# A change to a kernel

A Trainium2 kernel in raw Bass. Each change is traced through the code before it is run; then its result is given, and at the end why.

## The inputs

From the reference program:

~~~python
kernel_name = 'mk_prb_d2_jaxref_r8_9daaf6'
~~~

The reference program's inputs, by name, type and shape:

~~~text
L0_attn_encodings: float32 [8, 512, 128]
L0_attn_attn_w: float32 [384, 128]
L0_attn_attn_b: float32 [384]
L0_attn_out_w: float32 [128, 128]
L0_attn_out_b: float32 [128]
L0_ffn_w_fc: float32 [512, 128]
L0_ffn_b_fc: float32 [512]
L0_ffn_w_proj: float32 [128, 512]
L0_ffn_b_proj: float32 [128]
L1_attn_Wq: float32 [128, 128]
L1_attn_Wkv: float32 [256, 128]
L1_attn_Wo: float32 [128, 128]
L1_ffn_Wg: float32 [8, 128, 512]
L1_ffn_Wu: float32 [8, 128, 512]
L1_ffn_Wd: float32 [8, 512, 128]
~~~

## The kernel

This version passes the check below. Parts that the changes do not touch are left out, as marked.

~~~python
from contextlib import ExitStack
import numpy as np
import concourse.bass as bass
from concourse import mybir
F32 = mybir.dt.float32
F32R = mybir.dt.float32r
BF16 = mybir.dt.bfloat16
U32 = mybir.dt.uint32
ALU = mybir.AluOpType
ACT = mybir.ActivationFunctionType
AX = mybir.AxisListType
B, N, D = 8, 512, 128
HEADS, HD = 16, 8
P = 128
NT = N // P
PAIRS = HEADS // 2
STEPS = PAIRS * B
FFN = 512
NC = FFN // P
EXPERTS = 8
QBLK = 32
PARTS = 3
STACK = PARTS * PARTS * HD
MSTACK = 2 * 2 * HD
# ... lines 25 to 55 stand in the diff
    def inc(self, ins):
        self.n += 1
        return ins.then_inc(self.sem, 1)
    def ready(self):
        hold(self.eng, self.sem, self.base + self.n)
def build(nc, x, wq0, wk0, wv0, bq0, bk0, bv0, wo0, bo0, w_fc, b_fc, w_proj, b_proj,
          wq1, wk1, wv1, wo1, wg, wu, wd, out):
    q_d = nc.dram_tensor("q_parts_d", [STEPS + AHEAD, PARTS, PAIR_ROWS, N], BF16, kind="Internal").ap()
    k_d = nc.dram_tensor("k_parts_d", [STEPS + AHEAD, len(K_SLOTS), PAIR_ROWS, N], BF16, kind="Internal").ap()
    v_d = nc.dram_tensor("v_d", [STEPS, P, PV_COLS], F32, kind="Internal").ap()
    x1_d = nc.dram_tensor("x1_d", [B, P, NT * D], F32, kind="Internal").ap()
    fb_d = nc.dram_tensor("fc_bias_parts_d", [PARTS, FFN], BF16, kind="Internal").ap()
    with ExitStack() as keep:
        def sb(name, shape, dt, stack=keep):
# ... lines 70 to 76 stand in the diff
            xs = sb("xs", [P, B * N], F32, early)
            project(nc, 0, xs, xT, ident, identb, attn, banks, q_d, k_d, v_d, x1_d, fb_d,
                    (wq0, wk0, wv0, bq0, bk0, bv0), None, (x, w_fc, b_fc, w_proj, b_proj, bo0))
            attend(nc, 0, xT, None, None, identb, ident, attn, banks, q_d, k_d, v_d)
            project(nc, 1, xs, xT, ident, identb, attn, banks, q_d, k_d, v_d, x1_d, fb_d,
                    (wq1, wk1, wv1, None, None, None), wo0, None)
        acc = sb("acc", [P, B * N], F32)
        attend(nc, 1, xT, acc, (wg, wu, wd), identb, ident, attn, banks, q_d, k_d, v_d)
        finish(nc, acc, ident, attn, banks, x1_d, wo1, out)
def project(nc, layer, xs, xT, ident, identb, attn, banks, q_d, k_d, v_d, x1_d, fb_d, w, wo_in, ffn):
    wq_in, wk_in, wv_in, bq_in, bk_in, bv_in = w
    scale = float(HD) ** -0.5
    first = layer == 0
    with ExitStack() as ctx:
        L = f"p{layer}_"
        def sb(name, shape, dt=F32):
            return ctx.enter_context(nc.sbuf_tensor(L + name, shape, dt))
        def sem(name):
            return ctx.enter_context(nc.semaphore(L + name))
# ... lines 96 to 105 left out
        w_in, x_in = sem("w_in"), sem("x_in")
        setup = sem("setup")
        var_ready, rstd_ready, xn_ready = sem("var_ready"), sem("rstd_ready"), sem("xn_ready")
        tr_ready, xnT_ready, qkv_ready = sem("tr_ready"), sem("xnT_ready"), sem("qkv_ready")
        qk32_ready, v_ready = sem("qk32_ready"), sem("v_ready")
        hi_ready, rest_ready, mid_ready, lo_ready = sem("hi_ready"), sem("rest_ready"), sem("mid_ready"), sem("lo_ready")
        parts_out, v_out, end_out = sem("parts_out"), sem("v_out"), sem("end_out")
        dve_step, pool_step = sem("dve_step"), sem("pool_step")
        T_bank, Q_bank, K_bank, V_bank = banks[0:4]
        if first:
# ... lines 116 to 121 left out
            ones = sb("ones", [PARTS, P])
# ... lines 123 to 130 left out
            bias_split, bias_out, bias_in = sem("bias_split"), sem("bias_out"), sem("bias_in")
            magic_ready, shifted_ready, quant_ready = sem("magic_ready"), sem("shifted_ready"), sem("quant_ready")
            qT_ready, qT_copied = sem("qT_ready"), sem("qT_copied")
            h_ready, gelu_ready, y_ready, y_added = sem("h_ready"), sem("gelu_ready"), sem("y_ready"), sem("y_added")
            H_banks, QT_bank, Y_bank = banks[4:6], banks[6], banks[7]
            QT = QT_bank[:, 0:N // 2].bitcast(BF16)
            NQ = 1 + NT
            WQ = 2
        else:
            wo = sb("wo", [P, D])
            at, atT = sb("at", [P, NT, D]), sb("atT", [P, N])
            at_ready, atr_ready, atT_ready, ao_ready = sem("at_ready"), sem("atr_ready"), sem("atT_ready"), sem("ao_ready")
            x1_ready, x1_out = sem("x1_ready"), sem("x1_out")
            hi_x_ready, lo_x_ready = sem("hi_x_ready"), sem("lo_x_ready")
# ... lines 145 to 149 left out
        def _(sp):
# ... lines 151 to 156 left out
            if first:
                sp.dma_start(bq[:, :], bq_in).then_inc(w_in, 16)
                sp.dma_start(bk[:, :], bk_in).then_inc(w_in, 16)
                sp.dma_start(bv[:, :], bv_in.to_broadcast([P, D])).then_inc(w_in, 16)
# ... lines 161 to 171 left out
                sp.wait_ge(setup, 4)
# ... lines 173 to 182 left out
            with sp.Fori(0, B) as b:
# ... lines 184 to 189 left out
                if not first:
                    hold(sp, x1_ready, b + 1)
                    sp.dma_start(x1_w[b], xs[:, bass.ts(b, N)]).then_inc(x1_out, 16)
            wait(sp, parts_out, STORES * B)
            wait(sp, v_out, 16 * B)
            if not first:
                wait(sp, x1_out, 16 * B)
        @block.gpsimd
        def _(pool):
            nc.gpsimd.memset(minus_half[:, :], -0.5).then_inc(setup, 1)
            if first:
                nc.gpsimd.memset(zeros[:, :], 0.0).then_inc(setup, 1)
                nc.gpsimd.memset(ident[:, :], 0.0).then_inc(pool_step, 1)
                pool.wait_ge(pool_step, 1)
                nc.gpsimd.affine_select(out=ident[:, :], in_=ident[:, :], compare_op=ALU.not_equal, fill=1.0,
                                        base=0, pattern=[[-1, P]], channel_multiplier=1).then_inc(setup, 1)
                pool.wait_ge(setup, 3)
                nc.gpsimd.tensor_copy(identb[:, :], ident[:, :]).then_inc(setup, 1)
# ... lines 208 to 216 left out
            with pool.Fori(0, B) as b:
# ... lines 218 to 228 left out
                if first:
                    for t in range(NT):
# ... lines 231 to 234 left out
                        buf = (t + 1) % 2
# ... lines 236 to 241 left out
        def _(dve):
# ... lines 243 to 279 left out
            before, per = steps.n, [0]
            def body(b):
                st = Steps(dve, dve_step, before + b * DVE_STEPS)
                x_b = xs[:, bass.ts(b, N)]
                if not first:
                    for t in range(NT):
                        ins = nc.vector.tensor_copy(at[:, t, :].rearrange("p (u c) -> p u c", u=PAIRS),
# ... lines 287 to 302 left out
                for t in range(NT):
                    ins = nc.vector.tensor_scalar(xn[:, t, :], xs[:, bass.ds(b * N + t * D, D)], mv[:, t, 0:1], rstd[:, t:t + 1],
# ... lines 305 to 318 left out
                for t in range(NT):
                    ins = nc.vector.tensor_tensor(vs[:, :, t, :], V_bank[:, bass.ts(t, D)].rearrange("p (u c) -> p u c", u=PAIRS),
                                                  bv[:, :].rearrange("p (u c) -> p u c", u=PAIRS), ALU.add)
                ins.then_inc(v_ready, 1)
                if first:
                    for t in range(NT):
                        n, buf = WQ + NQ * b + 1 + t, (t + 1) % 2
# ... lines 326 to 329 left out
                    nc.vector.tensor_tensor(x_b, Y_bank[:, :], x_b, ALU.add).then_inc(y_added, 1)
                per[0] = st.n
            DVE_STEPS = 2 * NT + 2 * (1 + NT) if first else 2 * NT
# ... lines 333 to 336 left out
        def _(act):
            if first:
                for n, dst in enumerate((wfc[:, :], wpj[:, :, :].rearrange("p c n -> p (c n)"))):
                    wait(act, qT_ready, n + 1)
                    nc.scalar.activation(dst, QT, ACT.Copy).then_inc(qT_copied, 1)
            with act.Fori(0, B) as b:
                if not first:
                    wait(act, atr_ready, b + 1)
                    wait(act, ao_ready, b)
                    nc.scalar.activation(atT[:, :], AT_bank[:, :], ACT.Copy).then_inc(atT_ready, 1)
# ... lines 347 to 350 left out
                nc.scalar.activation(xnT[:, :], T_bank[:, :], ACT.Copy).then_inc(xnT_ready, 1)
                if not first:
                    nc.scalar.activation(xT[0][:, bass.ts(b, N)], T_bank[:, :], ACT.Copy).then_inc(hi_x_ready, 1)
                else:
                    wait(act, qT_ready, WQ + NQ * b + 1)
                    wait(act, h_ready, NT * b)
                    nc.scalar.activation(xqT[:, :], QT, ACT.Copy).then_inc(qT_copied, 1)
                for i in range(2):
                    wait(act, qk32_ready, 2 * b + i + 1)
                    wait(act, parts_out, STORES * b)
                    nc.scalar.activation(parts[:, i, 0, :], qk32[:, i, :], ACT.Copy).then_inc(hi_ready, 1)
                if not first:
                    for i in range(2):
                        wait(act, rest_ready, 2 * b + i + 1)
                        nc.scalar.activation(parts[:, i, 1, :], rest[:, i, :], ACT.Copy).then_inc(mid_ready, 1)
                else:
                    def hT(t):
                        wait(act, qT_ready, WQ + NQ * b + 2 + t)
                        nc.scalar.activation(hqT[:, t % 2, :, :].rearrange("p c n -> p (c n)"), QT, ACT.Copy).then_inc(qT_copied, 1)
                    for t in range(NT):
                        buf = (t + 1) % 2
                        wait(act, h_ready, NT * b + t + 1)
                        wait(act, shifted_ready, WQ + NQ * b + (t if t >= 2 else t - 1))
                        nc.scalar.activation(gelu[:, buf, :], H_banks[t % 2][:, :], ACT.Gelu).then_inc(gelu_ready, 1)
                        if t == 1:
                            for i in range(2):
                                wait(act, rest_ready, 2 * b + i + 1)
                                nc.scalar.activation(parts[:, i, 1, :], rest[:, i, :], ACT.Copy).then_inc(mid_ready, 1)
# ... lines 379 to 382 left out
        def _(pe):
            def turn(n, buf):
                wait(pe, quant_ready, n + 1)
                wait(pe, qT_copied, n)
                for c in range(NC):
                    ins = nc.tensor.transpose(QT[:, bass.ts(c, P)], quant[:, buf, bass.ts(c, P)], identb[:, :])
                ins.then_inc(qT_ready, 1)
            if first:
                pe.wait_ge(setup, 4)
# ... lines 392 to 397 left out
            with pe.Fori(0, B) as b:
                if not first:
                    wait(pe, at_ready, b + 1)
                    for t in range(NT):
                        ins = nc.tensor.transpose(AT_bank[:, bass.ts(t, P)], at[:, t, :], ident[:, :])
                    ins.then_inc(atr_ready, 1)
                    wait(pe, atT_ready, b + 1)
                    for t in range(NT):
                        ins = nc.tensor.matmul(AO_bank[:, bass.ts(t, D)], atT[:, bass.ts(t, P)], wo[:, :], start=True, stop=True)
                    ins.then_inc(ao_ready, 1)
# ... lines 408 to 411 left out
                for t in range(NT):
                    ins = nc.tensor.transpose(T_bank[:, bass.ts(t, P)], xn[:, t, :], ident[:, :])
                ins.then_inc(tr_ready, 1)
# ... lines 415 to 419 left out
                for t in range(NT):
                    ins = nc.tensor.matmul(V_bank[:, bass.ts(t, D)], xnT[:, bass.ts(t, P)], wv[:, :], start=True, stop=True)
                ins.then_inc(qkv_ready, 1)
                if first:
# ... lines 424 to 430 left out
                    def proj(t):
# ... lines 432 to 434 left out
                        for c in range(NC):
                            ins = nc.tensor.matmul(y, hqT[:, t % 2, c, :], wpj[:, c, :], start=False, stop=c == NC - 1)
                        if t == NT - 1:
                            ins.then_inc(y_ready, 1)
# ... lines 439 to 445 left out
def attend(nc, layer, xT, acc, experts, identb, ident, attn, banks, q_d, k_d, v_d):
    moe = experts is not None
    with ExitStack() as ctx:
        L = f"a{layer}_"
        def sb(name, shape, dt=F32):
            return ctx.enter_context(nc.sbuf_tensor(L + name, shape, dt))
        def sem(name):
            return ctx.enter_context(nc.semaphore(L + name))
        qs, ks = sb("qs", [P, 2, 2, N], BF16), sb("ks", [P, 2, 2, N], BF16)
        qm, km = sb("qm", [P, 2, 2, N], BF16), sb("km", [P, 2, 2, N], BF16)
# ... lines 456 to 469 stand in the diff
        masked, V_ready, pv_done, O_copied = sem("masked"), sem("V_ready"), sem("pv_done"), sem("O_copied")
        oT_ready, oT_used = sem("oT_ready"), sem("oT_used")
        T_banks, pv_bank = banks[2:4], banks[4]
        MASKS = 3
        if moe:
            wg_in, wu_in, wd_in = experts
            wst = sb("wst", [P, 3, FFN])
            w_hi, w_lo = sb("w_hi", [P, 2, 3, FFN], F32R), sb("w_lo", [P, 2, 3, FFN], F32R)
            RH = 4
            h = sb("h", [P, RH, N])
            h_hi, h_lo = sb("h_hi", [P, RH, N], F32R), sb("h_lo", [P, RH, N], F32R)
            w_in, w_hi_ready, w_lo_ready = sem("w_in"), sem("w_hi_ready"), sem("w_lo_ready")
            g_ready, u_ready, tanh_ready, silu_ready, h_ready = (
                sem(n) for n in ("g_ready", "u_ready", "tanh_ready", "silu_ready", "h_ready"))
            h_hi_ready, h_lo_ready, acc_ready, acc_added = (sem(n) for n in ("h_hi_ready", "h_lo_ready", "acc_ready", "acc_added"))
# ... lines 485 to 491 stand in the diff
                    for k in range(2):
                        step(f, k, None, 0, None)
                return
            with eng.Fori(0, EXPERTS // 2) as u:
                for s in range(2):
                    for k in range(2):
                        step(u * B + s * (B // 2), k, k, s, u)
# ... lines 499 to 512 stand in the diff
            def load_k(dst, buf, i, n, slot, done):
                sp.dma_start(dst[0:n * n * HD, buf, :, :], windows(k_d[i, slot:slot + n + 1], n)).then_inc(done[buf], 16)
            def load_q(dst, buf, i, n, done):
                src = q_d[i, 0:n, :, :].rearrange("(o a) r t -> o (a r) t", o=1).to_broadcast([n, n * PAIR_ROWS, N])
                sp.dma_start(dst[0:n * n * HD, buf, :, :], src).then_inc(done[buf], 16)
            def load_whole(buf, i):
                load_q(qs, buf, i, PARTS, whole_in)
                load_k(ks, buf, i, PARTS, WHOLE_SLOT, whole_in)
# ... lines 521 to 548 stand in the diff
                    hold(sp, V_ready, i)
                    sp.dma_start(vin[:, :, :, :, :].rearrange("p k t h d -> p k (t h d)"),
                                 v_d[bass.ds(i, 2)].rearrange("k p c -> p k c")).then_inc(v_in, 16)
                hold(sp, T_ready, NU * i)
# ... lines 553 to 568 stand in the diff
        @block.gpsimd
        def _(pool):
            credit(pool, [V_ready, masked] + ([h_lo_ready, w_lo_ready] if moe else []))
            nc.gpsimd.memset(qm[:, :, :, :], 0.0).then_inc(setup, 1)
            nc.gpsimd.memset(km[:, :, :, :], 0.0).then_inc(setup, 1)
# ... lines 574 to 582 stand in the diff
            pool.wait_ge(V_set, 2)
            if moe:
                for n in range(RH):
                    nc.gpsimd.memset(h_hi[:, n, :].bitcast(F32), 0.0).then_inc(setup, 1)
                    nc.gpsimd.memset(h_lo[:, n, :].bitcast(F32), 0.0).then_inc(setup, 1)
                nc.gpsimd.memset(w_hi[:, 1, 2, :].bitcast(F32), 0.0).then_inc(setup, 1)
                nc.gpsimd.memset(w_lo[:, 1, 2, :].bitcast(F32), 0.0).then_inc(setup, 1)
                nc.gpsimd.memset(acc[:, :], 0.0).then_inc(setup, 1)
                pool.sem_inc(h_lo_ready, LAG)
            def keep_causal(part, blocks):
                nc.gpsimd.affine_select(out=part, in_=part, compare_op=ALU.is_ge, fill=0.0, base=0,
                                        pattern=[[0, blocks], [1, P]], channel_multiplier=-1).then_inc(masked, 1)
            def lo(f, n):
                hold(pool, h_hi_ready, UG * f + n + 1)
                nc.gpsimd.tensor_tensor(h_lo[:, n % RH, :], h[:, n % RH, :], h_hi[:, n % RH, :].bitcast(F32),
                                        ALU.subtract).then_inc(h_lo_ready, 1)
            def split(x, buf):
                for m in range(3):
                    hold(pool, w_hi_ready, 3 * x + m + 1)
                    nc.gpsimd.tensor_tensor(w_lo[:, buf, m, :], wst[:, m, :], w_hi[:, buf, m, :].bitcast(F32),
                                            ALU.subtract).then_inc(w_lo_ready, 1)
            def step(f, k, b, s, u):
# ... lines 605 to 607 left out
                if k == 0:
                    hold(pool, v_in, 16 * (f + 1))
                hold(pool, pv_done, i)
                nc.gpsimd.tensor_copy(V[:, k, :, :, 0:HD], vin[:, k, :, :, :]).then_inc(V_ready, 1)
                if moe:
                    lo(f, NC * k)
                hold(pool, exp_done, NU * i + 4)
                keep_causal(E[:, k, 0:4, 0:P], 4)
                keep_causal(E[:, k, 2:4, N - P:N], 2)
                if moe:
                    lo(f, NC * k + 1)
                hold(pool, exp_done, NU * i + 5)
                keep_causal(E[:, k, 4, :].rearrange("p (h q) -> p h q", h=2)[:, :, 0:P], 2)
                if moe:
                    lo(f, NC * k + 2)
                    lo(f, NC * k + 3)
            if moe:
                split(0, 0)
            all_steps(pool, step)
# ... lines 627 to 643 stand in the diff
                    wait(act, g_ready, UG * f + n + 1)
                    nc.scalar.activation(h[:, n % RH, :], g_bank[:, :], ACT.Tanh, scale=0.5).then_inc(tanh_ready, 1)
                def hi(n):
                    wait(act, h_ready, UG * f + n + 1)
                    nc.scalar.activation(h_hi[:, n % RH, :], h[:, n % RH, :], ACT.Copy).then_inc(h_hi_ready, 1)
# ... lines 649 to 658 stand in the diff
                    n = NC * k
                    tanh(n)
                    exp(0)
# ... lines 662 to 725 stand in the diff
            def add_acc(n, b):
                wait(dve, acc_ready, n + 1)
                a = acc[:, bass.ts(b, N)]
                nc.vector.scalar_tensor_tensor(a, d_bank[:, :], 0.5, a, ALU.mult, ALU.add).then_inc(acc_added, 1)
            st = Steps(dve, dve_step)
# ... lines 731 to 776 stand in the diff
                                           start=True, stop=True)
# ... lines 778 to 799 stand in the diff
                nc.tensor.matmul(d_bank[:, :], lo_w, h_hi[:, r, :], start=False, stop=False)
                ins = nc.tensor.matmul(d_bank[:, :], hi_w, h_lo[:, r, :], start=False, stop=last)
                if last:
                    ins.then_inc(acc_ready, 1)
            def step(f, k, b, s, u):
                i = 2 * f + k
# ... lines 806 to 835 stand in the diff
                        wait(pe, freed, UG * f + NC * k + n)
                        hi_w, lo_w = w_hi[:, s, m, bass.ts(n, P)], w_lo[:, s, m, bass.ts(n, P)]
                        nc.tensor.matmul(bank[:, :], hi_w, xh, start=True, stop=False)
                        nc.tensor.matmul(bank[:, :], lo_w, xh, start=False, stop=False)
                        nc.tensor.matmul(bank[:, :], hi_w, xl, start=False, stop=True).then_inc(ready, 1)
                def down_late(n):
                    m = n - LAG
                    wait(pe, h_lo_ready, LAG + UG * f + NC * k + m + 1)
                    if m == 0:
                        wait(pe, acc_added, i + 1)
                    before = m < 0 and isinstance(b, int) and b == 0
                    down(m % NC, m % NC, 1 - s if before else s, m == 0, m == -1)
                if moe:
# ... lines 849 to 890 stand in the diff
                for n in range(1, NC):
# ... lines 892 to 897 stand in the diff
            return ctx.enter_context(nc.sbuf_tensor("f_" + name, shape, dt))
        def sem(name):
            return ctx.enter_context(nc.semaphore("f_" + name))
        wo, x1 = sb("wo", [P, D]), sb("x1", [P, B * N])
        at, accs, atT = sb("at", [P, 2, NT, D]), sb("accs", [P, 2, N]), sb("atT", [P, 2, N])
        y = sb("y", [P, B * N])
        w_in, x1_in, at_ready, accs_ready, atr_ready = (sem(n) for n in ("w_in", "x1_in", "at_ready", "accs_ready", "atr_ready"))
        atT_ready, ao_ready, y_ready, y_out = (sem(n) for n in ("atT_ready", "ao_ready", "y_ready", "y_out"))
        block = ctx.enter_context(nc.Block())
        @block.sync
        def _(sp):
            credit(sp, [at_ready, accs_ready, atr_ready, atT_ready, ao_ready, y_ready])
            sp.dma_start(wo[:, :], wo_in).then_inc(w_in, 16)
            sp.dma_start(x1[:, :].rearrange("p (b n) -> p b n", b=B), x1_d.rearrange("b p n -> p b n")).then_inc(x1_in, 16)
            out_t = out.rearrange("b (t p) d -> b p t d", p=P)
            with sp.Fori(0, B) as b:
                hold(sp, y_ready, b + 1)
                sp.dma_start(out_t[b], y[:, bass.ts(b, N)].rearrange("p (t d) -> p t d", t=NT)).then_inc(y_out, 16)
            sp.wait_ge(y_out, 16 * B)
        @block.vector
        def _(dve):
            def gather(b, k):
                for t in range(NT):
                    ins = nc.vector.tensor_copy(at[:, k, t, :].rearrange("p (u c) -> p u c", u=PAIRS), heads_of(attn, b, t))
                ins.then_inc(at_ready, 1)
                nc.vector.tensor_copy(accs[:, k, :], acc[:, bass.ts(b, N)]).then_inc(accs_ready, 1)
            def add(b, k):
                wait(dve, ao_ready, b + 1)
                nc.vector.tensor_tensor(y[:, bass.ts(b, N)], banks[2 + k][:, :], x1[:, bass.ts(b, N)], ALU.add).then_inc(y_ready, 1)
# ... lines 927 to 936 left out
        def _(act):
            with act.Fori(0, B // 2) as i:
                for k in range(2):
                    wait(act, atr_ready, 2 * i + k + 1)
                    nc.scalar.activation(atT[:, k, :], banks[k][:, :], ACT.Copy).then_inc(atT_ready, 1)
        @block.tensor
        def _(pe):
            pe.wait_ge(w_in, 16)
            with pe.Fori(0, B // 2) as i:
                for k in range(2):
                    b = 2 * i + k
                    wait(pe, at_ready, b + 1)
                    for t in range(NT):
                        ins = nc.tensor.transpose(banks[k][:, bass.ts(t, P)], at[:, k, t, :], ident[:, :])
                    ins.then_inc(atr_ready, 1)
# ... lines 952 to 954 left out
                    for t in range(NT):
                        o = banks[2 + k][:, bass.ts(t, D)]
                        nc.tensor.matmul(o, atT[:, k, bass.ts(t, P)], wo[:, :], start=True, stop=False)
                        ins = nc.tensor.matmul(o, accs[:, k, bass.ts(t, P)], ident[:, :], start=False, stop=True)
                    ins.then_inc(ao_ready, 1)
# ... lines 960 to 984 left out
~~~

## The check

Each version is built for the chip and then run in the instruction-level simulator with its race detector on. The run must end, and the outputs must be finite and agree with the reference within bounds. A version can fail by a data race, a semaphore race, a deadlock, NaN or inf, wrong values, a read of memory that it has not written, or a refusal by the build. The simulator fills memory that was never written with NaN and refuses most reads of bytes that still belong to an earlier tile. The race detector takes semaphore waits and drains, with what follows from them, as order. Queue order serves between TensorE's matmuls and transposes, except in the row-tile case below; on another engine it does not order a compute instruction's write after an earlier compute instruction's read, whatever the distance. It also counts as data races, when nothing orders them, two engines on one PSUM bank and 32-partition quadrant, reads included; two matmuls from different row tiles of one tiling mode into one bank and quadrant; and two Pool instructions in which different Q7 cores both read or both write the same 16 partitions, the cores being counted from each operand's start partition. A wait on an engine's compute instruction covers its earlier compute instructions. Most reads of SBUF or PSUM bytes last written under another tensor's name are refused, padding included.

## Change 1, to the kernel above

~~~diff
--- before.py
+++ after.py
@@ -25,31 +25,33 @@
 AHEAD = 3
 K_SLOTS = (1, 0, 1, 2, 0, 1)
 WHOLE_SLOT, SHALLOW_SLOT = 1, 0
-MROW = 96
+MROW, MROWS = 96, 4
 NEG = -1.0e30
 LN_EPS = 1e-5
 DEN_EPS = 1e-8
 MAGIC = 1.5 * 2.0 ** 20
 TINY = 2.0 ** -126
 PAIR_ROWS = 2 * HD
+HEADS_OF_PAIR = 2
 VW = 32
 PV_COLS = 2 * NT * HD
+START = 2
 UNITS = [[(0, 0, 0)], [(1, 0, 0)], [(0, 1, 0), (0, 3, 384)], [(1, 1, 0), (1, 3, 384)], [(0, 2, 0), (1, 2, 256)]]
 NU = len(UNITS)
 def width(kb):
     return N - P * kb
 def credit(eng, sems):
     for sem in sems:
-        eng.sem_inc(sem, 1)
+        eng.sem_inc(sem, START)
 def wait(eng, sem, count):
-    eng.wait_ge(sem, count + 1)
+    eng.wait_ge(sem, count + START)
 def hold(eng, sem, count):
     wait(eng, sem, count)
     eng.nop(nofuse=True)
 def windows(ap, n):
     return bass.AP(tensor=ap.tensor, offset=ap.offset, ap=[[PAIR_ROWS * N, n], [N, n * PAIR_ROWS], [1, N]])
 def heads_of(attn, b, t):
-    return attn[:, PV_COLS:].rearrange("p (u b t c) -> p u b t c", u=PAIRS, b=B, t=NT)[:, :, b, t, :]
+    return attn[:, 2 * PV_COLS:].rearrange("p (u b t c) -> p u b t c", u=PAIRS, b=B, t=NT)[:, :, b, t, :]
 class Steps:
     def __init__(self, eng, sem, base=0):
         self.eng, self.sem, self.base, self.n = eng, sem, base, 0
@@ -70,7 +72,7 @@
             return stack.enter_context(nc.sbuf_tensor(name, shape, dt))
         ident = sb("ident", [P, P], F32)
         identb = sb("identb", [P, P], BF16)
-        attn = sb("attn", [P, (STEPS + 1) * PV_COLS], F32)
+        attn = sb("attn", [P, (STEPS + 2) * PV_COLS], F32)
         banks = [keep.enter_context(nc.psum_tensor(f"bank{i}", [P, N], F32)) for i in range(8)]
         xT = sb("xT_hi", [P, B * N], F32R), sb("xT_lo", [P, B * N], F32R)
         with ExitStack() as early:
@@ -456,14 +458,12 @@
         E = sb("E", [P, 2, NU, N])
         vin, V = sb("vin", [P, 2, NT, 2, HD]), sb("V", [P, 2, NT, 2, VW])
         mask = sb("mask", [P, N], BF16)
-        mx = sb("mx", [P, NT, 2])
+        mx = sb("mx", [P, 2, NT, 2])
         nm = sb("nm", [P, NT, 2, 2], BF16)
-        mrow = sb("mrow", [4, 2, N], BF16)
         O = sb("O", [P, N])
         odd, num, rden = sb("odd", [P, NT, 2, HD + 1]), sb("num", [P, NT, 2, HD + 1]), sb("rden", [P, NT, 2])
         setup, V_set, O_set, dve_step = sem("setup"), sem("V_set"), sem("O_set"), sem("dve_step")
-        shallow_in, whole_in, mrow_in = ([sem(f"{n}{i}") for i in range(2)]
-                                               for n in ("shallow_in", "whole_in", "mrow_in"))
+        shallow_in, whole_in = ([sem(f"{n}{i}") for i in range(2)] for n in ("shallow_in", "whole_in"))
         v_in = sem("v_in")
         S_ready, S_used, T_ready, exp_done = sem("S_ready"), sem("S_used"), sem("T_ready"), sem("exp_done")
         nm_ready, mT_ready, mrow_ready = sem("nm_ready"), sem("mT_ready"), sem("mrow_ready")
@@ -485,7 +485,8 @@
             g_bank, u_bank, d_bank = banks[5:8]
             UG = 2 * NC
             LAG = 3
-            SETUP = 6 + 2 * RH + 3
+        SETUP = 7 + 2 * HEADS_OF_PAIR
+        ZEROS = 2 * RH + 3 if moe else 0
         def all_steps(eng, step):
             if not moe:
                 with eng.Fori(0, STEPS // 2) as f:
@@ -499,14 +500,13 @@
                     with eng.Fori(1, B // 2) as c:
                         for k in range(2):
                             step(u * B + s * (B // 2) + c, k, 2 * c + k, s, u)
-        def turn_bank(s, use):
-            return banks[(7 * s + use) % 2]
         def S_bank(s, j):
-            return turn_bank(s, 0 if j == 0 else j + 1)
+            return banks[(7 * s + 2 + j) % 2 if moe else (NU * s + j) % 2]
         def O_bank(s):
-            return turn_bank(s, 1)
+            return banks[7 * s % 2] if moe else banks[5]
         def M_bank(s):
-            return turn_bank(s, 6)[0:4, 0:N // 2].bitcast(BF16)
+            bank = banks[(7 * s + 1) % 2] if moe else banks[6]
+            return bank[MROW:MROW + MROWS, 0:N // 2].bitcast(BF16)
         block = ctx.enter_context(nc.Block())
         @block.sync
         def _(sp):
@@ -521,28 +521,22 @@
             def load_shallow(buf, i):
                 load_q(qm, buf, i, 2, shallow_in)
                 load_k(km, buf, i, 2, SHALLOW_SLOT, shallow_in)
-            def load_mrow(buf):
-                sp.dma_start(qs[MROW:MROW + 2, buf, :, :], mrow[:, buf, :]).then_inc(mrow_in[buf], 16)
             def load_expert(x):
                 sp.dma_start(wst[:, 0, :], wg_in[x]).then_inc(w_in, 16)
                 sp.dma_start(wst[:, 1, :], wu_in[x]).then_inc(w_in, 16)
                 sp.dma_start(wst[:, 2, :].rearrange("p (c n) -> p c n", c=NC), wd_in[x].rearrange("(c p) n -> p c n", p=P)).then_inc(w_in, 16)
-            credit(sp, shallow_in + whole_in + mrow_in + [v_in])
-            wait(sp, setup, 5)
+            credit(sp, shallow_in + whole_in + [v_in])
+            sp.wait_ge(setup, SETUP)
             load_shallow(0, 0)
             load_shallow(1, 1)
             load_whole(0, 0)
             if moe:
                 load_expert(0)
-            wait(sp, mrow_ready, 1)
-            load_mrow(0)
             wait(sp, S_ready, NU)
             load_shallow(0, 2)
             if moe:
                 wait(sp, w_lo_ready, 3)
                 load_expert(1)
-            wait(sp, mrow_ready, 2)
-            load_mrow(1)
             def step(f, k, b, s, u):
                 i, o = 2 * f + k, 1 - k
                 if k == 0:
@@ -553,16 +547,12 @@
                 load_whole(o, i + 1)
                 hold(sp, S_ready, NU * (i + 2))
                 load_shallow(o, i + 3)
-                hold(sp, mrow_ready, i + 3)
-                hold(sp, T_ready, NU * (i + 1))
-                load_mrow(k)
                 if moe and isinstance(b, int) and b == 1:
                     hold(sp, w_lo_ready, 3 * (2 * u + s + 2))
                     load_expert((u + 1) % (EXPERTS // 2) * 2 + s)
             all_steps(sp, step)
             for buf, n in ((0, STEPS // 2 + 2), (1, STEPS // 2 + 1)):
                 wait(sp, shallow_in[buf], 32 * n)
-                wait(sp, mrow_in[buf], 16 * (STEPS // 2 + 1))
             wait(sp, whole_in[0], 32 * (STEPS // 2 + 1))
             if moe:
                 sp.wait_ge(w_in, 48 * (EXPERTS + 2))
@@ -574,9 +564,17 @@
             nc.gpsimd.memset(qs[:, :, :, :], 0.0).then_inc(setup, 1)
             nc.gpsimd.memset(ks[:, :, :, :], 1.0).then_inc(setup, 1)
             nc.gpsimd.memset(mask[:, :], 0.0).then_inc(setup, 1)
-            pool.wait_ge(setup, 5)
+            nc.gpsimd.memset(E[:, 1, :, :], 1.0).then_inc(setup, 1)
+            pool.wait_ge(setup, 6)
             nc.gpsimd.affine_select(out=mask[:, N - P:N], in_=mask[:, N - P:N], compare_op=ALU.is_ge, fill=NEG,
                                     base=0, pattern=[[-1, P]], channel_multiplier=1).then_inc(setup, 1)
+            for head in range(HEADS_OF_PAIR):
+                for n in range(2):
+                    pool.wait_ge(setup, 7 + 2 * head + n)
+                    ones = ks[MROW:P, :, head, :]
+                    nc.gpsimd.affine_select(out=ones, in_=ones, compare_op=ALU.not_equal, fill=0.0, base=-(2 * n + 1 - head),
+                                            pattern=[[0, 2], [0, N]], channel_multiplier=1).then_inc(setup, 1)
+            pool.wait_ge(setup, SETUP)
             nc.gpsimd.memset(V[:, :, :, :, :], 0.0).then_inc(V_set, 1)
             pool.wait_ge(V_set, 1)
             nc.gpsimd.memset(V[:, :, :, :, HD:HD + 1], 1.0).then_inc(V_set, 1)
@@ -627,17 +625,18 @@
         @block.scalar
         def _(act):
             credit(act, [exp_done, mrow_ready, O_copied] + ([w_hi_ready, tanh_ready, h_hi_ready] if moe else []))
-            def copy_mrow(k, i):
+            def copy_mrow(s, k, i):
                 wait(act, mT_ready, i + 1)
-                nc.scalar.activation(mrow[:, k, :], M_bank(k), ACT.Copy).then_inc(mrow_ready, 1)
+                nc.scalar.activation(qs[MROW:MROW + MROWS, k, :, :], M_bank(s).unsqueeze(1).to_broadcast([MROWS, HEADS_OF_PAIR, N]),
+                                     ACT.Copy).then_inc(mrow_ready, 1)
             def split(x, buf):
                 act.wait_ge(w_in, 48 * (x + 1))
                 for m in range(3):
                     nc.scalar.activation(w_hi[:, buf, m, :], wst[:, m, :], ACT.Copy).then_inc(w_hi_ready, 1)
             if moe:
                 split(0, 0)
-            copy_mrow(0, 0)
-            copy_mrow(1, 1)
+            act.wait_ge(setup, SETUP)
+            copy_mrow(1, 0, 0)
             def step(f, k, b, s, u):
                 i = 2 * f + k
                 def tanh(n):
@@ -649,10 +648,8 @@
                 def exp(j):
                     wait(act, T_ready, NU * i + j + 1)
                     nc.scalar.activation(E[:, k, j, :], T_banks[(NU * k + j) % 2][:, :], ACT.Exp).then_inc(exp_done, 1)
-                def minus_maxima():
-                    wait(act, mrow_in[k], 16 * (f + 1))
-                    copy_mrow(k, i + 2)
                 def outputs():
+                    wait(act, oT_ready, i + 1)
                     wait(act, pv_done, i + 1)
                     nc.scalar.activation(O[:, :], pv_bank[:, :], ACT.Copy).then_inc(O_copied, 1)
                 if moe:
@@ -662,64 +659,87 @@
                     exp(1)
                     hi(n)
                     tanh(n + 1)
+                    copy_mrow(k, 1 - k, i + 1)
                     exp(2)
-                    exp(3)
+                    outputs()
                     hi(n + 1)
                     tanh(n + 2)
-                    exp(4)
+                    exp(3)
                     hi(n + 2)
                     tanh(n + 3)
-                    minus_maxima()
+                    exp(4)
                     hi(n + 3)
-                    outputs()
                     if isinstance(b, int) and b == 0:
                         wait(act, acc_ready, i + 1)
                         split(2 * u + s + 1, 1 - s)
                 else:
-                    for j in range(NU):
-                        exp(j)
+                    exp(0)
+                    exp(1)
+                    copy_mrow(k, 1 - k, i + 1)
+                    exp(2)
                     outputs()
-                    minus_maxima()
+                    exp(3)
+                    exp(4)
             all_steps(act, step)
+            wait(act, oT_ready, STEPS + 1)
+            wait(act, pv_done, STEPS + 1)
+            nc.scalar.activation(O[:, :], pv_bank[:, :], ACT.Copy).then_inc(O_copied, 1)
         @block.vector
         def _(dve):
             nc.vector.memset(O[:, :], 1.0).then_inc(O_set, 1)
             nc.vector.memset(pv_bank[:, :], 0.0).then_inc(O_set, 1)
             credit(dve, [S_used, nm_ready, oT_used, dve_step] + ([silu_ready, h_ready, acc_added] if moe else []))
-            dve.wait_ge(setup, 6)
+            dve.wait_ge(setup, SETUP)
             def maxima(s, pair, j):
                 hold(dve, S_ready, NU * pair + j + 1)
                 for head, kb, col in UNITS[j]:
                     w = width(kb)
                     scores = S_bank(s, j)[:, col:col + w]
                     ins = nc.vector.tensor_tensor_reduce(scores, scores, mask[:, N - w:N], 1.0, NEG,
-                                                         ALU.add, ALU.max, mx[:, NT - 1 - kb, head:head + 1])
+                                                         ALU.add, ALU.max, mx[:, s, NT - 1 - kb, head:head + 1])
                 ins.then_inc(S_used, 1)
-            def negate(pair, st):
+            def negate(k, pair, st):
                 wait(dve, S_used, NU * (pair + 1))
-                st.inc(nc.vector.tensor_scalar(nm[:, :, 0, :], mx[:, :, :], -1.0, None, ALU.mult))
+                wait(dve, mT_ready, pair)
+                st.inc(nc.vector.tensor_scalar(nm[:, :, 0, :], mx[:, k, :, :], -1.0, None, ALU.mult))
+            def negate_rest(k, st):
                 st.ready()
-                nc.vector.scalar_tensor_tensor(nm[:, :, 1, :], mx[:, :, :], -1.0, nm[:, :, 0, :],
+                nc.vector.scalar_tensor_tensor(nm[:, :, 1, :], mx[:, k, :, :], -1.0, nm[:, :, 0, :],
                                                ALU.mult, ALU.subtract).then_inc(nm_ready, 1)
-            def normalize(s, pair, st):
-                wait(dve, oT_ready, pair + 1)
-                oT = O_bank(s)[:, :].rearrange("p (t k c) -> p t k c", t=NT, k=4)
-                st.inc(nc.vector.tensor_copy(odd[:, :, :, :], oT[:, :, 2:4, 0:HD + 1]))
+            def sum_blocks_odd(k, i, st):
+                wait(dve, oT_ready, i + 1)
+                st.inc(nc.vector.tensor_copy(odd[:, :, :, :], blocks(k)[:, :, 2:4, 0:HD + 1]))
+            def sum_blocks(k, i, st):
                 st.ready()
-                st.inc(nc.vector.tensor_tensor(num[:, :, :, :], oT[:, :, 0:2, 0:HD + 1], odd[:, :, :, :], ALU.add))
+                nc.vector.tensor_tensor(num[:, :, :, :], blocks(k)[:, :, 0:2, 0:HD + 1], odd[:, :, :, :], ALU.add).then_inc(oT_used, 1)
+            def add_eps(i, st):
+                wait(dve, oT_used, i + 1)
+                st.inc(nc.vector.tensor_scalar(num[:, :, :, HD], num[:, :, :, HD], DEN_EPS, None, ALU.add))
+            def invert(i, st):
+                if moe:
+                    st.ready()
+                else:
+                    wait(dve, oT_used, i + 1)
+                st.inc(nc.vector.reciprocal(rden[:, :, :], num[:, :, :, HD]))
+            def divide(i, st):
                 st.ready()
+                st.inc(nc.vector.tensor_tensor(attn[:, bass.ts(i, PV_COLS)].rearrange("p (t h d) -> p t h d", t=NT, h=2),
+                                               num[:, :, :, 0:HD], rden[:, :, :].unsqueeze(3).to_broadcast([P, NT, 2, HD]), ALU.mult))
+            def blocks(k):
+                return O_bank(k)[:, :].rearrange("p (t k c) -> p t k c", t=NT, k=4)
+            def normalize(k, i, st):
+                sum_blocks_odd(k, i, st)
+                sum_blocks(k, i, st)
                 if moe:
-                    st.inc(nc.vector.tensor_scalar(num[:, :, :, HD], num[:, :, :, HD], DEN_EPS, None, ALU.add))
-                    st.ready()
-                st.inc(nc.vector.reciprocal(rden[:, :, :], num[:, :, :, HD]))
-                st.ready()
-                nc.vector.tensor_tensor(attn[:, bass.ts(pair, PV_COLS)].rearrange("p (t h d) -> p t h d", t=NT, h=2),
-                                        num[:, :, :, 0:HD], rden[:, :, :].unsqueeze(3).to_broadcast([P, NT, 2, HD]),
-                                        ALU.mult).then_inc(oT_used, 1)
-            def product(f, n):
+                    add_eps(i, st)
+                invert(i, st)
+                divide(i, st)
+            def silu(f, n):
                 hn = h[:, n % RH, :]
                 wait(dve, tanh_ready, UG * f + n + 1)
                 nc.vector.scalar_tensor_tensor(hn, hn, 1.0, g_bank[:, :], ALU.add, ALU.mult).then_inc(silu_ready, 1)
+            def product(f, n):
+                hn = h[:, n % RH, :]
                 wait(dve, u_ready, UG * f + n + 1)
                 wait(dve, silu_ready, UG * f + n + 1)
                 nc.vector.tensor_tensor(hn, hn, u_bank[:, :], ALU.mult).then_inc(h_ready, 1)
@@ -731,46 +751,68 @@
             for pair in range(2):
                 for j in range(NU):
                     maxima(pair, pair, j)
-                negate(pair, st)
+                if pair == 0:
+                    negate(0, 0, st)
+                    negate_rest(0, st)
             before = st.n
             DVE_STEPS = 1 + 3 + moe
             def step(f, k, b, s, u):
                 i, n = 2 * f + k, NC * k
                 st = Steps(dve, dve_step, before + i * DVE_STEPS)
                 if moe:
+                    silu(f, n)
+                    negate(1 - k, i + 1, st)
                     product(f, n)
+                    negate_rest(1 - k, st)
+                    sum_blocks_odd(k, i, st)
+                    silu(f, n + 1)
+                    sum_blocks(k, i, st)
+                    product(f, n + 1)
+                    add_eps(i, st)
+                    silu(f, n + 2)
+                    invert(i, st)
+                    product(f, n + 2)
+                    divide(i, st)
                     maxima(k, i + 2, 0)
-                    product(f, n + 1)
-                    normalize(k, i, st)
                     maxima(k, i + 2, 1)
+                    silu(f, n + 3)
+                    add_acc(i, B - 1 if isinstance(b, int) and b == 0 else b - 1)
+                    product(f, n + 3)
+                    for j in range(2, NU):
+                        maxima(k, i + 2, j)
+                else:
+                    negate(1 - k, i + 1, st)
+                    negate_rest(1 - k, st)
+                    maxima(k, i + 2, 0)
+                    sum_blocks_odd(k, i, st)
+                    maxima(k, i + 2, 1)
+                    sum_blocks(k, i, st)
                     maxima(k, i + 2, 2)
-                    product(f, n + 2)
-                    add_acc(i, B - 1 if isinstance(b, int) and b == 0 else b - 1)
+                    invert(i, st)
                     maxima(k, i + 2, 3)
+                    divide(i, st)
                     maxima(k, i + 2, 4)
-                    negate(i + 2, st)
-                    product(f, n + 3)
-                else:
-                    maxima(k, i + 2, 0)
-                    normalize(k, i, st)
-                    for j in range(1, NU):
-                        maxima(k, i + 2, j)
-                    negate(i + 2, st)
                 assert st.n == DVE_STEPS
             if moe:
-                dve.wait_ge(setup, SETUP)
+                dve.wait_ge(setup, SETUP + ZEROS)
             all_steps(dve, step)
             if moe:
                 add_acc(STEPS, B - 1)
-            normalize(0, STEPS, Steps(dve, dve_step, before + STEPS * DVE_STEPS))
+            st = Steps(dve, dve_step, before + STEPS * DVE_STEPS)
+            normalize(0, STEPS, st)
+            normalize(0, STEPS + 1, st)
         @block.tensor
         def _(pe):
             credit(pe, [S_ready, T_ready, mT_ready, pv_done, oT_ready] + ([g_ready, u_ready, acc_ready] if moe else []))
             def S(s, pair, j, g):
                 if j == 0:
                     wait(pe, shallow_in[s], 32 * (g + 1))
-                if j != 2:
-                    wait(pe, S_used, NU * pair + (0, 1, None, 2, 3)[j])
+                if not moe or j >= 2:
+                    wait(pe, S_used, NU * pair + j - 1)
+                elif j == 0:
+                    wait(pe, oT_used, pair - 1)
+                else:
+                    wait(pe, mrow_ready, pair)
                 for head, kb, col in UNITS[j]:
                     w, q0 = width(kb), P * (NT - 1 - kb)
                     ins = nc.tensor.matmul(S_bank(s, j)[:, col:col + w], qm[:, s, head, q0:q0 + P], km[:, s, head, 0:w],
@@ -778,22 +820,41 @@
                 ins.then_inc(S_ready, 1)
             def maxima_rows(s, pair):
                 wait(pe, nm_ready, pair + 1)
+                wait(pe, mrow_ready, pair)
                 for t in range(NT):
-                    ins = nc.tensor.transpose(M_bank(s)[:, bass.ts(t, P)], nm[:, t, :, :].rearrange("p r h -> p (r h)"), identb[:, :])
+                    ins = nc.tensor.transpose(M_bank(s)[:, bass.ts(t, P)], nm[:, t, :, :].rearrange("p r h -> p (r h)"), identb[:, :],
+                                              tile_position=(0, MROW))
                 ins.then_inc(mT_ready, 1)
-            def outputs(s, pair):
-                wait(pe, O_copied, pair)
-                wait(pe, mrow_ready, pair + 2)
+            def outputs(s, i):
+                wait(pe, O_copied, i)
+                wait(pe, oT_used, i)
+                if moe:
+                    wait(pe, S_used, NU * (i + 2) - 1)
                 for t in range(NT):
                     ins = nc.tensor.transpose(O_bank(s)[:, bass.ts(t, P)], O[:, bass.ts(t, P)], ident[:, :])
                 ins.then_inc(oT_ready, 1)
+            def PV(k, i):
+                wait(pe, masked, MASKS * i)
+                wait(pe, V_ready, i)
+                wait(pe, O_copied, i)
+                place = {(head, kb): (j, col) for j, unit in enumerate(UNITS) for head, kb, col in unit}
+                for tiles in ((0, 1), (3, 2)):
+                    for kb in tiles:
+                        for head in range(2):
+                            (j, col), blk, w = place[head, kb], head + (2 if kb in (1, 2) else 0), width(kb)
+                            ins = nc.tensor.matmul(pv_bank[VW * blk:VW * (blk + 1), N - w:N], V[:, k, kb, head, :],
+                                                   E[:, k, j, col:col + w], start=kb in (0, 1), stop=kb in (3, 2))
+                ins.then_inc(pv_done, 1)
             pe.wait_ge(O_set, 2)
+            pe.wait_ge(setup, SETUP)
+            pe.wait_ge(V_set, 2)
             for pair in range(2):
                 for j in range(NU):
-                    if j == 2:
-                        wait(pe, mrow_ready, pair)
+                    if moe and pair == 1 and j == 0:
+                        wait(pe, S_used, NU - 1)
                     S(pair, pair, j, 0)
-                maxima_rows(pair, pair)
+                if pair == 0:
+                    maxima_rows(1, 0)
             def down(n, r, weights, start, last):
                 hi_w, lo_w = w_hi[:, weights, 2, bass.ts(n, P)], w_lo[:, weights, 2, bass.ts(n, P)]
                 nc.tensor.matmul(d_bank[:, :], hi_w, h_hi[:, r, :], start=start, stop=False)
@@ -806,30 +867,15 @@
                 def T(j):
                     if j == 0:
                         wait(pe, whole_in[k], 32 * (f + 1))
-                        wait(pe, mrow_in[k], 16 * (f + 1))
-                    if j >= 2:
-                        wait(pe, exp_done, NU * i + j - 1)
+                        wait(pe, mrow_ready, i + 1)
+                    wait(pe, exp_done, NU * i + j - 1)
                     for head, kb, col in UNITS[j]:
                         w = width(kb)
                         ins = nc.tensor.matmul(T_banks[(NU * k + j) % 2][:, col:col + w], ks[:, k, head, bass.ts(kb, P)],
                                                qs[:, k, head, N - w:N], start=True, stop=True)
                     ins.then_inc(T_ready, 1)
                 def S_next(j):
-                    if j == 2:
-                        wait(pe, oT_used, i + 1)
                     S(k, i + 2, j, f + 1)
-                def PV():
-                    wait(pe, masked, MASKS * (i + 1))
-                    wait(pe, V_ready, i + 1)
-                    wait(pe, O_copied, i)
-                    place = {(head, kb): (j, col) for j, unit in enumerate(UNITS) for head, kb, col in unit}
-                    for tiles in ((0, 1), (3, 2)):
-                        for kb in tiles:
-                            for head in range(2):
-                                (j, col), blk, w = place[head, kb], head + (2 if kb in (1, 2) else 0), width(kb)
-                                ins = nc.tensor.matmul(pv_bank[VW * blk:VW * (blk + 1), N - w:N], V[:, k, kb, head, :],
-                                                       E[:, k, j, col:col + w], start=kb in (0, 1), stop=kb in (3, 2))
-                    ins.then_inc(pv_done, 1)
                 def gate_up(n):
                     xh, xl = xT[0][:, bass.ts(b, N)], xT[1][:, bass.ts(b, N)]
                     for m, bank, ready, freed in ((0, g_bank, g_ready, silu_ready), (1, u_bank, u_ready, h_ready)):
@@ -849,42 +895,42 @@
                     if isinstance(b, int) and b == 0:
                         wait(pe, w_lo_ready, 3 * (2 * u + s + 1))
                     gate_up(0)
-                    down_late(0)
+                    outputs(k, i)
                     T(0)
                     T(1)
+                    down_late(0)
+                    gate_up(1)
+                    maxima_rows(k, i + 1)
+                    PV(1 - k, i)
+                    T(2)
+                    down_late(1)
+                    gate_up(2)
                     S_next(0)
-                    gate_up(1)
-                    down_late(1)
-                    T(2)
-                    outputs(k, i)
+                    T(3)
                     S_next(1)
-                    T(3)
+                    down_late(2)
+                    gate_up(3)
                     S_next(2)
-                    gate_up(2)
-                    down_late(2)
+                    T(4)
                     S_next(3)
-                    T(4)
+                    down_late(3)
                     S_next(4)
-                    gate_up(3)
-                    down_late(3)
-                    maxima_rows(k, i + 2)
-                    PV()
                 else:
                     T(0)
                     T(1)
                     S_next(0)
+                    maxima_rows(k, i + 1)
+                    S_next(1)
+                    outputs(k, i)
                     T(2)
-                    outputs(k, i)
-                    S_next(1)
+                    S_next(2)
+                    PV(1 - k, i)
                     T(3)
-                    S_next(2)
+                    S_next(3)
                     T(4)
-                    S_next(3)
                     S_next(4)
-                    PV()
-                    maxima_rows(k, i + 2)
             if moe:
-                pe.wait_ge(setup, SETUP)
+                pe.wait_ge(setup, SETUP + ZEROS)
                 down(0, 0, 1, True, False)
             all_steps(pe, step)
             if moe:
@@ -892,6 +938,8 @@
                     wait(pe, h_lo_ready, LAG + NC * (STEPS - 1) + n + 1)
                     down(n, n, 1, False, n == NC - 1)
             outputs(0, STEPS)
+            PV(1, STEPS)
+            outputs(0, STEPS + 1)
 def finish(nc, acc, ident, attn, banks, x1_d, wo_in, out):
     with ExitStack() as ctx:
         def sb(name, shape, dt=F32):
~~~

### Trace

1. Hunks in order.
   - Constants: `MROWS`, `HEADS_OF_PAIR`, and `START = 2` in `credit` and `wait`. `heads_of` skips two slots.
   - `attn` gains a slot.
   - `mx` becomes [P, 2, NT, 2]; `mrow` and `mrow_in` go. `SETUP = 11`, `ZEROS = 11` for moe.
   - `S_bank`, `O_bank`, `M_bank` are remapped; `M_bank` now sits at partitions 96:100.
   - sync: the mrow DMAs and their waits go.
   - Pool: a memset of `E[:, 1]` and four `affine_select` on `ks[96:128]`.
   - ACT: `copy_mrow` writes `qs` directly; `outputs` moves.
   - DVE: negate and normalize are cut into pieces and interleaved; `mx` is indexed by s.
   - PE: S waits, `maxima_rows`, `outputs`, `PV` and the step order change; the tail gains `PV(1, STEPS)` and `outputs(0, STEPS + 1)`.

2. Credits. `eng.sem_inc(sem, START)` adds 2 and `wait_ge(sem, count + START)` asks for 2 more, so counts agree. The smallest counts seen are -1, for example `exp_done, NU * i + j - 1` at i=0, j=0: a wait for 1, met by the credit. Consistent.

3. Setup counts. Pool memsets qm, km, qs, ks, mask and E: 6. The mask select gives 7. The loop waits for 7, 8, 9, 10 and ends at 11 = `SETUP`. The moe memsets add 8 + 2 + 1 = 11 = `ZEROS`. Each Pool instruction that rewrites an earlier one's bytes has a wait between them. With `base=-(2n+1-head)`, head 0 zeroes rows 1 and 3 and head 1 zeroes rows 0 and 2. This matches `nm` rows ordered (r, h), if the channel index starts at the operand; the Trainium skill does not say.

4. `qs` rows. `copy_mrow` writes partitions 96:100 while `load_q` writes 0:72, so no overlap. Rows 72:96 and 100:128 of `qs` stay 0. Does the copy for pair i+1 overtake T of pair i-1, which reads the same buffer? It waits for `mT_ready` i+2, signalled after `maxima_rows(k, i + 1)`, which PE issues after those T matmuls. Closed by `wait(act, mT_ready, i + 1)`. T(0) in turn waits `mrow_ready, i + 1`.

5. Pipeline shift. `PV(1 - k, i)` now handles pair i-1, and call 0 reads `E[:, 1]` (ones) and `V[:, 1]` (set up), covered by `pe.wait_ge(setup, SETUP)` and `pe.wait_ge(V_set, 2)`. `outputs` call i then carries pair i-2, hence `attn` slots 2 to 65 and `2 * PV_COLS`. Pool's V copy at step i holds `pv_done, i`, which covers PV call i-1, the last reader of `V[:, k]`. E is rewritten only after `T_ready` of step i, behind that PV on the PE queue.

6. PSUM, layer 0. S unit x = 5*pair + j uses bank x%2 and waits for `S_used` x-1, so unit x-2 is consumed. O is bank 5, M bank 6, T banks 2 and 3, pv bank 4. No sharing.

7. PSUM, layer 1. In step i: O in bank k, M in bank 1-k, S unit j in bank (k+j)%2.
   - O waits `S_used, NU * (i + 2) - 1` = 5i+9, covering pair i+1's unit 3, the last user of bank k.
   - M waits `nm_ready`, covering unit 4 in bank 1-k.
   - S0 waits `oT_used` i+1 and S1 waits `mrow_ready` i+2; later units wait for the unit two back.

   In the preamble, pair 1's unit 0 goes to bank 1 and waits `S_used, NU - 1`, covering unit 3. The Trainium skill's PSUM page asks for ordering by bank and quadrant; the steady loop has it.

8. DVE reuse. Does `maxima(k, i + 2, 0)` overwrite `mx[:, k]` while `negate_rest(k, st)` of the step before still reads it? In layer 0, S_next(0) follows on PE the previous step's `maxima_rows`, which waited for `nm_ready` of that negate; the maxima hold on `S_ready` carries it. In layer 1 `maxima_rows` comes before S_next(0) in the same step. `odd` is guarded through `oT_ready` and `oT_used`; `num` and `rden` through `st.ready()`. Step counts: negate, odd, invert, divide make 4, plus `add_eps` 5 for moe, agreeing with `DVE_STEPS`.

9. Layer 0 progress, middle step. PE S_next(2) needs maxima 0 of pair i+2, which needs S_next(0), already issued. `sum_blocks_odd` needs `outputs`, issued before T(2). ACT `outputs` needs PV call i, issued before T(3), and T(3) needs only exp(1). No cycle. The tail, `outputs(0, 64)`, `PV(1, 64)`, `outputs(0, 65)`, has ACT's extra copy giving `O_copied` 65, and DVE's two `normalize` calls; with `moe` false there is no `S_used` wait. Layer 0 ends.

10. Layer 1 tail. Does the `if moe:` wait in `outputs` hold up outside the loop?
    - `S_used` is incremented only by `ins.then_inc(S_used, 1)` in `maxima`.
    - The preamble calls it 2*5 = 10 times.
    - `all_steps` with moe runs 4 trips of u, 2 of s, and 2 + 3*2 = 8 steps each: 64 steps, 5 maxima each, 320.
    - The total is 330, and with the credit the semaphore ends at 332.

    First trip: `outputs(0, 0)` asks 5*2-1 = 9, met by the preamble. Last loop step, i=63: 5*65-1 = 324, reachable. `outputs(0, STEPS)`, i=64: 5*66-1 = 329, so `wait_ge` 331, met by 332.

11. `outputs(0, STEPS + 1)`, i=65: `NU * (i + 2) - 1` = 5*67-1 = 334, so `wait_ge(S_used, 336)`. The semaphore stops at 332. DVE's code after the loop holds only `add_acc` and two `normalize` calls, neither touching `S_used`; there is no pair 66 to supply units 330 to 333. PE therefore stops before the transposes of the last outputs. DVE's second `normalize` then waits for `oT_ready` 66, which never comes. The finding stands on every schedule: a hang at the end of layer 1's attention.

12. Remaining places. The `copy_mrow` operand is a step-0 broadcast PSUM read at partitions 96:100 to SBUF, within ScalarE's access rules. The transpose output starts at partition 96 with column tile 96, matching `tile_position=(0, MROW)`. SBUF shrinks on balance (2048 bytes of `mrow` gone, about 290 added). The sync tail's counts for `shallow_in` and `whole_in` are unchanged.

13. Weighing. The accesses traced before the tail are ordered by waits, and values agree as far as printed lines show; the channel index in step 3 is the only doubt. The unreachable count in `wait(pe, S_used, NU * (i + 2) - 1)` at i = 65 is certain, so the run is expected to stop with PE and DVE waiting for ever.

Verdict before the run: it deadlocks (chance of passing: 3 in 100).

### Result

The version deadlocked.

~~~text
DeadlockException: Deadlock detected!
simulate(): machine quiescent with 14 timeline(s) still parked — deadlock:
  The program has branches, so an instruction said to be still to come may never run.
  Core 0: PE is stuck at I-5640 (Matmult, kernel.py:834): a1_S_used (Sem192) is 332 and must be >= 336. Everything found on this core that adds to it has run; DVE I-6311 (ISA, kernel.py:698) is the last in program order.
  Core 0: ACT is stuck at I-5650 (EventSemaphore, just after kernel.py:686): barrier_Pool_Activation_PE_DVE_SP_release (Sem97) is 0 and must be >= 1. PL I-5659 (EventSemaphore) would add 4, but comes 1 instruction after I-5658, where PL is stuck; 1 more instruction would add to it.
  Core 0: PL is stuck at I-5658 (EventSemaphore): barrier_Pool_Activation_PE_DVE_SP_gather (Sem96) is 2 and must be >= 4. SP I-5897 (Drain) would add 1, but comes 19 instructions after I-5656, where SP is stuck; 5 more instructions would add to it.
  Core 0
~~~

## Trying a fix

Step 11 found this fault. The message's PE line shows `a1_S_used` at 332, needing 336: the `outputs(0, STEPS + 1)` wait. The named DVE instruction is the last adder. The repair must cap the count at the `NU * (STEPS + 2)` increments that exist.

~~~diff
--- before.py
+++ after.py
@@ -830,5 +830,6 @@
                 wait(pe, oT_used, i)
                 if moe:
-                    wait(pe, S_used, NU * (i + 2) - 1)
+                    tail = isinstance(i, int) and i > STEPS
+                    wait(pe, S_used, NU * (STEPS + 2) if tail else NU * (i + 2) - 1)
                 for t in range(NT):
                     ins = nc.tensor.transpose(O_bank(s)[:, bass.ts(t, P)], O[:, bass.ts(t, P)], ident[:, :])
~~~

The last call now asks for 330 plus the credit, exactly 332, so every score unit is consumed before the transposes. Bank 0's previous output is covered by `oT_used` 65, and `O_copied` 65 comes from ACT's extra copy. Loop counts and memory use stay the same. The remaining risk is a race or wrong value that the deadlock hid, in the reordered DVE and PE steps or the mask rows; the printed waits appear to order them. Chance of passing: 86 in 100.

The patched version passed the check.

The run confirms that the capped wait ends and the check found no second fault behind it; the patched version was not run on a chip. The patch cures the fault and gives up no overlap: DVE issues every `maxima` before the tail's `normalize`, so `wait(pe, oT_used, i)` already implies 330. "must cap the count" is false: bank 0 needs 329, which the preceding call has waited for. The code shows no other place to mend.

## Why change 1 failed

The rule, from the code and the message, is that a wait above the final value of a semaphore that is only incremented never ends. Before the change, `outputs` waited for `mrow_ready, pair + 2` and was called once after the loop: it asked for 66, and two preamble copies with one per step supplied 66. A chip would hang too: the Trainium skill's hang page lists unsatisfiable semaphore waits as a cause (not run).

The trace in hindsight. The forecast was right. Step 11 decided it, on step 10's count.

Step 8 is false in "`num` and `rden` through `st.ready()`": the first read of `num` after `sum_blocks` is ordered by `wait(dve, oT_used, i + 1)`, in `add_eps` for moe and in `invert` otherwise. The step is right that `oT_ready` and `oT_used` guard the next overwrite of `odd`, but it leaves out that the read of `odd` in `sum_blocks` is ordered by `st.ready()`. Neither leaves a gap.

Step 3 left the channel index of `affine_select` open; the deadlock does not settle it, but the patched version, which keeps those lines, passed the check.

To carry over. When a pipeline is deepened and a helper with a wait indexed by step is called again after the loop, compute the count for each extra call and compare it with the semaphore's final total, credit included.
